# A change to a kernel

A Trainium2 kernel in raw Bass. Each change is traced through the code before it is run; then its result is given, and at the end why.

## The inputs

From the reference program:

~~~python
kernel_name = 'mk_adj_resnorm_d2_adj_512_899bd4'
~~~

The reference program's inputs, by name, type and shape:

~~~text
x: float32 [32, 512, 512]
adj: float32 [512, 512]
L0_gnn_weight: float32 [512, 512]
L0_gnn_bias: float32 [512]
L1_gnn_w_qkv: float32 [512, 1536]
L1_gnn_w_proj: float32 [512, 512]
L1_gnn_b_proj: float32 [512]
L1_gnn_ln_gamma: float32 [512]
L1_gnn_ln_beta: float32 [512]
~~~

## The kernel

This version passes the check below. Parts that the changes do not touch are left out, as marked.

~~~python
from contextlib import ExitStack
import concourse.bass as bass
from concourse import mybir
F32 = mybir.dt.float32
F32R = mybir.dt.float32r
BF16 = mybir.dt.bfloat16
ALU = mybir.AluOpType
ACT = mybir.ActivationFunctionType
P = 128
EPS = 1e-5
MASKED = -1.0e30
def graph_layers(nc, x, adj, w0, b0, wqkv, wproj, bproj, gamma, beta, out):
    B, N, D = x.shape
    T = N // P
    HEAD = 64
    PAIRS = D // (2 * HEAD)
# ... lines 17 to 23 left out
    def f32(ap):
        return ap.bitcast(F32)
    with ExitStack() as whole:
        def keep(name, shape, dt):
            return whole.enter_context(nc.sbuf_tensor(name, shape, dt))
        w_hi = keep("w_hi", [P, 4, T, D], F32R)
        w_lo = keep("w_lo", [P, 4, T, D], F32R)
        mask_bias = keep("mask_bias", [P, T, N], BF16)
        bproj_row = keep("bproj_row", [P, D], F32)
        gamma_row = keep("gamma_row", [P, D], F32)
# ... lines 34 to 39 left out
        psum = [whole.enter_context(nc.psum_tensor(f"bank{i}", [P, 512], F32)) for i in range(8)]
        def load_u_turned(sp, b):
            for j in range(T):
                cols = slice(j * P, (j + 1) * P)
                sp.dma_start(f32(xt_hi[:, :, cols]), uth_dram[b, j]).then_inc(xt_loaded, 16)
                sp.dma_start(f32(xt_lo[:, :, cols]), utl_dram[b, j]).then_inc(xt_loaded, 16)
        with ExitStack() as first:
            def sb(name, shape, dt):
                return first.enter_context(nc.sbuf_tensor(name, shape, dt))
            def sem(name):
                return whole.enter_context(nc.semaphore(name))
# ... lines 51 to 62 left out
            ub = sb("ub", [P, T, D], F32)
# ... lines 64 to 69 left out
            shift = sb("shift", [P, T], F32)
# ... lines 71 to 84 left out
            def load_w(sp, g):
                sp.dma_start(w_in[:, g % T, :], w_dram[g // T][:, g % T, :]).then_inc(w_loaded[g % T], 16)
            with nc.Block() as block:
                @block.sync
                def _(sp):
                    sp.dma_start(adj_in[:], rows(adj)).then_inc(adj_loaded, 16)
                    sp.dma_start(x_in[:], rows(x[0])).then_inc(x_loaded, 16)
                    sp.dma_start(w0_in[:], rows(w0)).then_inc(w0_loaded, 16)
                    sp.dma_start(b0_row[:], b0.partition_broadcast(P)).then_inc(b0_loaded, 16)
                    for g in range(T):
                        load_w(sp, g)
                    for row, src in ((beta_row, beta), (bproj_row, bproj), (gamma_row, gamma)):
                        sp.dma_start(row[:], src.partition_broadcast(P)).then_inc(rows_loaded, 16)
# ... lines 98 to 105 left out
                def _(pe):
                    pe.wait_ge(ident_made, 2)
                    pe.wait_ge(adj_loaded, 16)
                    for m in range(T):
                        for n in range(T):
                            last = pe.transpose(psum[m][:, n * P:(n + 1) * P], adj_in[:, n, m * P:(m + 1) * P],
                                                ident[:])
                        last.then_inc(adj_turned, 1)
                @block.scalar
                def _(act):
                    for m in range(T):
                        act.wait_ge(adj_turned, m + 1)
                        act.activation(adjt_hi[:, m, :], psum[m][:], ACT.Copy).then_inc(adjt_hi_made, 1)
# ... lines 119 to 150 left out
            HALF = P // 2
# ... lines 152 to 158 left out
            def turn_two(pe, b, r):
                for j in range(2):
                    for d in range(T):
                        for i in range(2):
                            h = slice(i * HALF, (i + 1) * HALF)
                            cols = slice((j * T + d) * HALF, (j * T + d + 1) * HALF)
                            last = pe.transpose(turn_bank(b, 2 * r + i)[:, cols],
                                                u[h, 2 * r + j, d * P:(d + 1) * P], ident[h, h])
                            if j == 1 and d == T - 1:
                                last.then_inc(u_turned, 1)
            block = whole.enter_context(nc.Block())
            @block.sync
            def _(sp):
                def store_ut(b, j):
                    cols = slice(j * P, (j + 1) * P)
                    sp.wait_ge(utlo_made, b * 4 + (j // 2 * 2 + 2))
                    sp.dma_start(uth_dram[b, j], f32(ut_hi[:, :, cols])).then_inc(ut_stored[j], 16)
                    sp.dma_start(utl_dram[b, j], f32(ut_lo[:, :, cols])).then_inc(ut_stored[j], 16)
                def store_ub(b):
                    sp.wait_ge(ub_made, b * 4 + 4)
                    sp.dma_start(rows(ub_dram[b]), ub[:]).then_inc(ub_stored, 16)
                def load_x(b):
                    sp.wait_ge(xb_made, b * 4)
                    sp.dma_start(x_in[:], rows(x[b])).then_inc(x_loaded, 16)
                def more_w(first):
                    for g in range(first, first + T):
                        sp.wait_ge(wlo_made, g - 3)
                        load_w(sp, g)
                def batch(b, first=False, last=False):
# ... lines 188 to 195 left out
                    if last:
                        sp.wait_ge(yz_done, b * 8 + 4)
                        for j in range(T):
                            sp.wait_ge(ut_stored[j], 32)
# ... lines 200 to 210 left out
                sp.wait_ge(ub_stored, 16 * B)
                for j in range(T):
                    sp.wait_ge(ut_stored[j], 32 * B)
            @block.gpsimd
            def _(pool):
                def add_beta(b, j, first):
# ... lines 217 to 219 left out
                    pool.tensor_tensor(ub[:, j, :], u[:, j, :], beta_row[:], ALU.add).then_inc(ub_made, 1)
                def add_b0(b, j):
# ... lines 222 to 224 left out
                    pool.tensor_tensor(xb[:, j, :], x_in[:, j, :], b0_row[:], ALU.add).then_inc(xb_made, 1)
# ... lines 226 to 243 left out
            def _(pe):
                def y(b, j, first=False):
                    bank = yz_bank[j]
# ... lines 247 to 249 left out
                    for a, c in ((x_hi, adjt_hi), (x_hi, adjt_lo), (x_lo, adjt_hi)):
                        if j == 0 and c is adjt_hi:
                            pe.wait_ge(xhi_made if a is x_hi else xlo_made, b * 4 + 4)
                        for m in range(T):
# ... lines 254 to 257 left out
                            last = pe.matmul(bank[:], a[:, m, j * P:(j + 1) * P], c[:, m, :],
                                             start=n == 0, stop=n == 11)
                            n += 1
                    last.then_inc(yz_done, 1)
                def z(b, j):
                    bank = yz_bank[j]
                    if isinstance(b, int) and b == 0 and j == 0:
                        pe.wait_ge(w0lo_made, T)
                    for m in range(T):
                        if j == 0:
                            pe.wait_ge(ylo_made, b * 4 + (m + 1))
                        for i, (a, c) in enumerate(((yt_hi, w0_hi), (yt_hi, w0_lo), (yt_lo, w0_hi))):
                            last = pe.matmul(bank[:], a[:, m, j * P:(j + 1) * P], c[:, m, :],
                                             start=m == 0 and i == 0, stop=m == 3 and i == 2)
                    last.then_inc(yz_done, 1)
# ... lines 273 to 291 left out
            def _(act):
                def x_hi_part(b):
                    act.wait_ge(x_loaded, b * 16 + 16)
                    for m in range(T):
                        act.activation(x_hi[:, m, :], x_in[:, m, :], ACT.Copy).then_inc(xhi_made, 1)
                def y_hi_part(b, j):
                    act.wait_ge(yz_done, b * 8 + (j + 1))
                    act.activation(yt_hi[:, j, :], yz_bank[j][:], ACT.Copy).then_inc(yhi_made, 1)
# ... lines 300 to 303 left out
                def ut_hi_part(b, j):
                    act.wait_ge(u_turned, b * 4 + (j // 2 * 2 + 2))
                    if not (isinstance(b, int) and b == 0):
                        for stored in ut_stored[j // 2 * 2:j // 2 * 2 + 2]:
                            act.wait_ge(stored, b * 32)
                    act.activation(ut_part(ut_hi, j), turned_part(b, j), ACT.Copy).then_inc(uthi_made, 1)
                def w0_hi_part():
                    act.wait_ge(w0_loaded, 16)
                    for m in range(T):
                        act.activation(w0_hi[:, m, :], w0_in[:, m, :], ACT.Copy).then_inc(w0hi_made, 1)
# ... lines 314 to 349 left out
            def _(dve):
# ... lines 351 to 373 left out
                def row_shift(b, j):
                    dve.wait_ge(rstd_made, b * 4 + (j + 1))
                    dve.tensor_scalar(shift[:, j:j + 1], mean_var[:, j, 0:1], rstd[:, j:j + 1], -1.0,
                                      ALU.mult, ALU.mult).then_inc(shift_made, 1)
# ... lines 378 to 386 left out
                def w_lo_part(b, g):
                    if isinstance(b, int) and b < 2:
                        g += 8 * b
                        dve.wait_ge(whi_made, g + 1)
                        dve.tensor_tensor(w_lo[:, g // T, g % T, :], w_in[:, g % T, :],
                                          f32(w_hi[:, g // T, g % T, :]), ALU.subtract).then_inc(wlo_made, 1)
# ... lines 393 to 428 left out
        with ExitStack() as second:
            def sb(name, shape, dt):
                return second.enter_context(nc.sbuf_tensor(name, shape, dt))
            def sem(name):
                return second.enter_context(nc.semaphore(name))
# ... lines 434 to 439 left out
            pt_hi = sb("pt_hi", [P, 2, T, N], F32R)
            pt_lo = sb("pt_lo", [P, 2, T, N], F32R)
            ot_hi = sb("ot_hi", [P, PAIRS, N], F32R)
            ot_lo = sb("ot_lo", [P, PAIRS, N], F32R)
            ot = sb("ot", [P, N], F32)
            o = sb("o", [P, T, D], F32)
            ub = [sb(f"ub_row{i}", [P, D], F32) for i in range(2)]
# ... lines 447 to 453 left out
            shift = sb("o_shift", [P, T, 2], F32)
            s_bank, t_bank, o_bank = psum[0:2], psum[2:4], psum[4:6]
            g_bank = psum[6:8] + o_bank
            TOP, BOTTOM = slice(0, HEAD), slice(HEAD, P)
            STEPS = PAIRS * T
# ... lines 459 to 462 left out
            proj_half = sem("proj_half")
            qk_half = sem("qk_half")
            pv_half = sem("pv_half")
            scores_made = sem("scores_made")
            max_found = sem("max_found")
# ... lines 468 to 471 left out
            pthi_made = sem("pthi_made")
            ptlo_made = sem("ptlo_made")
            pv_done = sem("pv_done")
            ot_half = sem("ot_half")
            ot_summed = sem("ot_summed")
            othi_made = sem("othi_made")
            otlo_made = sem("otlo_made")
# ... lines 479 to 484 left out
            proj_done = sem("proj_done")
            o_made = sem("o_made")
# ... lines 487 to 492 left out
            ub_added = sem("ub_added")
            gamma_done = sem("gamma_done")
            t_made = sem("t_made")
            o_added = sem("o_added")
            u_loaded = [sem(f"u_loaded{i}") for i in range(2)]
            last_u_loaded = sem("last_u_loaded")
            u_added = sem("u_added")
            y_made = sem("y_made")
            y_stored = sem("y_stored")
            O_STEP = [7, 7, 8, 9]
            U_STEP = [8, 8, 12, 12]
            Z_STEP = [9, 9, 13, 13]
            G_STEP = [10, 11, 14, 15]
            S_STEP = [11, 12, 15, 16]
            R_STEP = [15, 15, 17, 17]
            assert max(S_STEP) <= max(R_STEP) < 2 * STEPS
            def turned(i):
                return t_bank[i][:].rearrange("p (a m n) -> p a m n", a=2, m=T)
            def turned_into(rows, k, i):
                first = k % T * P + i * HEAD
                return rows[:, :, :, first:first + HEAD]
            def rows_of(b, n):
# ... lines 515 to 520 stand in the diff
                rows = [(b, n) for n in rows_at(k, steps)] if last_part else []
                if not (isinstance(b, int) and b < 2):
                    rows += [(b - 1, n) for n in rows_at(k + STEPS, steps)]
                return rows
            def rows_left(steps):
                return [n for n in range(T) if steps[n] >= STEPS]
            def pair_before(b, group):
                return (b, group - 1) if group > 0 else (b - 1, PAIRS - 1)
            @block.sync
            def _(sp):
                def load_xt(b):
                    sp.wait_ge(v_done, b * 4)
                    load_u_turned(sp, b)
                def load_ub(b, n, free=False):
                    if not free:
                        sp.wait_ge(u_added, b * 4 + (n - 5))
                    sp.dma_start(ub[n % 2][:], ub_dram[b - 1, n * P:(n + 1) * P, :]).then_inc(u_loaded[n % 2], 16)
                def load_last_ub(n):
                    sp.dma_start(rows_of(B, n)[1], ub_dram[B - 1, n * P:(n + 1) * P, :]).then_inc(last_u_loaded, 16)
                def store(b, n):
                    sp.dma_start(out[b - 1, n * P:(n + 1) * P, :], o[:, n, :]).then_inc(y_stored, 16)
                def finish(b, more=True):
                    load_ub(b, 2)
# ... lines 544 to 553 stand in the diff
                load_xt(1)
                with sp.Fori(1, B - 1, 1) as b:
                    load_xt(b + 1)
                    finish(b)
                sp.wait_ge(v_done, B * 4)
                for n in range(T):
                    load_last_ub(n)
                finish(B - 1, more=False)
                for n in range(T):
                    sp.wait_ge(y_made, B * 4 + (n - 3))
                    store(B, n)
                sp.wait_ge(y_stored, 64 * B)
            @block.gpsimd
            def _(pool):
                def normalise(b, k):
                    pool.wait_ge(inv_made, b * STEPS + (k + 1))
                    strip, rest = slice(0, STRIP), slice(STRIP, N)
                    pool.tensor_tensor(probs[:, k % 2, 0, strip], probs[:, k % 2, 0, strip],
                                       inv_sums[:, k % 4, 0:1].to_broadcast((P, STRIP)), ALU.mult)
                    for a, cols in ((0, rest), (1, slice(0, N))):
                        pool.tensor_scalar(probs[:, k % 2, a, cols], probs[:, k % 2, a, cols],
                                           inv_sums[:, k % 4, a:a + 1], 0.0, ALU.mult, ALU.add)\
                            .then_inc(probs_made, 1)
                def power(b, n, i):
                    pool.wait_ge(eps_added[i], b * 4 + (n - 3))
                    pool.tensor_tensor(rstd[:, n, i:i + 1], var_eps[:, n, i:i + 1], half_neg[:], ALU.pow)\
# ... lines 580 to 597 stand in the diff
                        .then_inc(otlo_made, 1)
                def batch(b, last_part=True, more=True):
                    for k in range(STEPS):
                        group, part = divmod(k, T)
                        for n in rows_at(k - 1, O_STEP) if last_part else ():
                            power(b, n, 0)
# ... lines 604 to 613 left out
                        if part == 1 and group != 1 and (last_part or group > 0):
                            ot_lo_part(*pair_before(b, group))
                normalise(0, 0)
                batch(0, last_part=False)
                batch(1)
                with pool.Fori(2, B - 1, 1) as b:
                    batch(b)
# ... lines 621 to 633 stand in the diff
                    pair, n = k // T % PAIRS, k % T
                    if n == 0:
                        pe.wait_ge(qklo_made, (b + k // STEPS) * 8 + (2 * pair + 2))
                    parts = ((q_hi, k_hi), (q_hi, k_lo), (q_lo, k_hi))
                    if not (isinstance(b, int) and b * STEPS + k == 0):
                        pe.wait_ge(max_found, b * 32 + 2 * k)
                    for i, (l, r) in enumerate(parts):
                        if i == 2 and turn_next is not None:
                            ready_to_turn(*turn_next)
                        for a in range(2):
                            h = slice(a * HEAD, (a + 1) * HEAD)
                            last = pe.matmul(s_bank[a][:], l[h, pair, n * P:(n + 1) * P], r[h, pair, :],
                                             start=i == 0, stop=i == 2)
                            if i == 2:
                                last.then_inc(scores_made, 1)
                def ready_to_turn(b, k):
                    pe.wait_ge(probs_made, b * 32 + (2 * k + 2))
                    if not (isinstance(b, int) and b * STEPS + k == 0):
                        pe.wait_ge(ptlo_made, b * 32 + 2 * k)
                def turn(k):
                    for a in range(2):
                        for m in range(T):
                            for i, h in enumerate((TOP, BOTTOM)):
                                cols = slice((a * T + m) * HEAD, (a * T + m + 1) * HEAD)
                                last = pe.transpose(t_bank[i][:, cols], probs[h, k % 2, a, m * P:(m + 1) * P],
# ... lines 659 to 678 stand in the diff
                            elif m == T - 1 and part is (pt_hi, pt_lo)[run]:
                                last.then_inc(pv_half, 1)
                def half_pair(banks, left, right, run, first, end):
                    top = pe.matmul(banks[run][:], left[run][TOP], right[run][TOP], start=run == 0 and first,
                                    stop=run == 1 and end)
                    bottom = pe.matmul(banks[1 - run][:], left[1 - run][BOTTOM], right[1 - run][BOTTOM],
                                       start=run == 0 and first, stop=run == 1 and end)
                    return top, bottom
                def qk_matmuls(b, first, count):
                    begin = isinstance(b, int) and b == 0
                    for g in range(first, first + count):
# ... lines 690 to 692 left out
                        if g % 24 == 0:
# ... lines 694 to 698 left out
                            elif i == 0:
                                if isinstance(b, int) and b == 1:
                                    pe.wait_ge(vlo_made, 2)
                                else:
                                    pe.wait_ge(o_made, b * 4 - 6)
                            elif i == 4:
                                pe.wait_ge(qklo_made, b * 8 + 2)
                            else:
                                pe.wait_ge(ot_summed, b * 8 + (i // 2 - 5))
# ... lines 708 to 714 left out
                        if g % 12 == 11:
                            for piece in pieces:
                                piece.then_inc(qk_done if run else qk_half, 1)
                def v_matmuls(b, first, count):
                    for g in range(first, first + count):
                        n, run, (m, s) = g // 24 * 2, g // 12 % 2, divmod(g % 12, 3)
                        if g % 24 == 0:
# ... lines 722 to 725 left out
                            else:
                                pe.wait_ge(ot_summed, b * 8)
# ... lines 728 to 733 left out
                        if g % 12 == 11:
                            for piece in pieces:
                                piece.then_inc(v_done if run else v_half, 1)
                def project(b, first, count):
                    for g in range(first, first + count):
                        n, run, (p, s) = g // 24 * 2, g // 12 % 2, divmod(g % 12, 3)
                        if g % 24 == 0:
                            if n == 0:
                                pe.wait_ge(otlo_made, b * 4 - 1)
                                if not (isinstance(b, int) and b == B):
                                    pe.wait_ge(vlo_made, b * 4 + 2)
                            elif not (isinstance(b, int) and b == B):
                                pe.wait_ge(ot_summed, b * 8 + 2)
                        elif g % 12 == 0:
                            pe.wait_ge(proj_half, b * 4 + (n - 2))
                        elif g == 9:
                            pe.wait_ge(otlo_made, b * 4)
                        a, c = ((ot_hi, w_hi), (ot_hi, w_lo), (ot_lo, w_hi))[s]
                        pieces = half_pair([g_bank[n], g_bank[n + 1]],
                                           [a[:, p, (n + w) * P:(n + w + 1) * P] for w in range(2)],
                                           [c[:, 3, p, :]] * 2, run, g % 12 == 0, g % 12 == 11)
# ... lines 755 to 760 stand in the diff
                            v_matmuls(b, first, count)
                        elif group == 1 and last_part:
                            project(b, first, count)
                        elif 2 <= group < PAIRS and more:
                            qk_matmuls(b + 1, 48 * (group - 2) + first, count)
                        elif group == PAIRS and more:
# ... lines 767 to 781 left out
                    def low_outputs(b, p, between=None):
                        attend_v(b, p, pt_lo, 1)
                        if between is not None:
                            fill(*between)
                        attend_v(b, p, pt_lo, 0)
# ... lines 787 to 807 left out
                    def last_step(k, group):
# ... lines 809 to 814 left out
                        elif group == 1 and last_part:
                            pe.wait_ge(o_made, b * 4)
                        elif group >= 2 and more:
                            pe.wait_ge(qklo_made, b * 8 + (4 * group + 4))
                        else:
                            pe.wait_ge(ot_summed, b * 8 + 2 * group)
                        attend_v(b, group, pt_hi, 0)
                        if more_fill:
                            fill(group + 1, 6, 2)
                        attend_v(b, group, pt_hi, 1)
# ... lines 825 to 835 stand in the diff
                last_turn(pe, 1)
                qk_matmuls(0, 24, 12)
                pe.wait_ge(l0_res_made, 4 * B)
                scores(0, 0)
# ... lines 840 to 844 left out
                v_matmuls(0, 0, 7)
                ready_to_turn(0, 0)
                v_matmuls(0, 7, 1)
                batch(0, last_part=False)
# ... lines 849 to 855 stand in the diff
                    for a in range(2):
                        act.wait_ge(max_found, b * 32 + (2 * k + a + 1))
                        act.activation(probs[:, k % 2, a, :], probs[:, k % 2, a, :], ACT.Exp,
                                       bias=bias_row[:, k % 4, a:a + 1], scale=-1.0,
                                       accum_out=sums[:, k % 4, a:a + 1]).then_inc(exp_made, 1)
                def pt_hi_part(b, k):
                    act.wait_ge(probs_turned, b * 32 + (2 * k + 2))
                    for i in range(2):
                        act.activation(turned_into(pt_hi, k, i), turned(i), ACT.Copy).then_inc(pthi_made, 1)
# ... lines 865 to 868 left out
                def v_hi_part(b, n):
                    act.wait_ge(v_done, b * 4 + (n // 2 * 2 + 2))
                    act.activation(v[:, n, :, 0, :], g_bank[n][:].rearrange("p (h d) -> p h d", d=HEAD),
                                   ACT.Copy).then_inc(vhi_made, 1)
                def ot_halves(b, p):
                    act.wait_ge(pv_done, b * 8 + (2 * p + 2))
                    if not (isinstance(b, int) and b * PAIRS + p == 0):
# ... lines 876 to 881 stand in the diff
                        act.wait_ge(proj_done, b * 4)
                    act.activation(ot_hi[:, p, :], ot[:], ACT.Copy).then_inc(othi_made, 1)
# ... lines 884 to 890 stand in the diff
                    act.activation(o[:, n, :], rows_of(b, n)[0], ACT.Identity, bias=shift[:, n, 1:2],
                                   scale=rstd[:, n, 1:2]).then_inc(y_made, 1)
                def unit_hi(b, k, i, more):
                    if k // T == 0:
                        v_hi_part(b, i)
                    elif k // T >= 2 and more:
                        qk_hi_part(b + 1, (k // T - 2) * 4 + i)
                def batch(b, last_part=True, more=True):
                    for k in range(STEPS):
# ... lines 900 to 906 stand in the diff
                            ot_halves(*pair_before(b, group))
                        if part in (1, 2):
                            unit_hi(b, k, 2 * part - 2, more)
                            unit_hi(b, k, 2 * part - 1, more)
                        if part == 1 and group != 1 and (last_part or group > 0):
                            ot_hi_part(*pair_before(b, group))
# ... lines 913 to 923 left out
                for i in range(4, 2 * PAIRS):
                    qk_hi_part(0, i)
                for j in range(T):
                    act.wait_ge(l0_ut_stored[j], 32 * B)
                batch(0, last_part=False)
                batch(1)
# ... lines 930 to 939 stand in the diff
            def _(dve):
                def masked_max(b, k, waited=False):
                    if not waited:
                        dve.wait_ge(scores_made, b * 32 + (2 * k + 2))
                    for a in range(2):
                        dve.tensor_tensor_reduce(probs[:, k % 2, a, :], s_bank[a][:], mask_bias[:, k % T, :],
                                                 -SCALE, 3.0e38, ALU.add, ALU.min,
                                                 bias_row[:, k % 4, a:a + 1]).then_inc(max_found, 1)
# ... lines 948 to 955 left out
                def pt_lo_part(b, k):
                    if k % T == 0 and not (isinstance(b, int) and b * STEPS + k == 0):
                        dve.wait_ge(pv_done, b * 8 + k // 2)
                    for i in range(2):
                        dve.wait_ge(pthi_made, b * 32 + (2 * k + i + 1))
                        dve.tensor_tensor(turned_into(pt_lo, k, i), turned(i), f32(turned_into(pt_hi, k, i)),
                                          ALU.subtract).then_inc(ptlo_made, 1)
# ... lines 963 to 967 left out
                def v_lo_part(b, n):
                    dve.wait_ge(vhi_made, b * 4 + (n + 1))
                    dve.tensor_tensor(v[:, n, :, 1, :], g_bank[n][:].rearrange("p (h d) -> p h d", d=HEAD),
                                      f32(v[:, n, :, 0, :]), ALU.subtract).then_inc(vlo_made, 1)
                def ot_sum(b, p):
                    for a in range(2):
# ... lines 974 to 982 stand in the diff
                    dve.wait_ge(stats_made[i], 1)
                    dve.wait_ge(stats_made[i], b * 4 + (n - 3))
                    dve.bn_aggr(mean_var[:, n, i, :], stats[:, n, i, :]).then_inc(mean_made[i], 1)
                    dve.wait_ge(mean_made[i], b * 4 + (n - 3))
                    dve.tensor_scalar(var_eps[:, n, i:i + 1], mean_var[:, n, i, 1:2], EPS, None, ALU.add)\
                        .then_inc(eps_added[i], 1)
                def row_shift(b, n, i):
                    dve.wait_ge(rstd_made[i], b * 4 + (n - 3))
                    dve.tensor_scalar(shift[:, n, i:i + 1], mean_var[:, n, i, 0:1], rstd[:, n, i:i + 1], -1.0,
# ... lines 992 to 998 stand in the diff
                    dve.wait_ge(o_made, b * 4 + (n - 3))
                    statistics(b, n, 0, o[:, n, :])
                def add_layernorm(n):
                    t_row = rows_of(B, n)[0]
                    dve.scalar_tensor_tensor(out=t_row, in0=o[:, n, :], scalar=mean_var[:, n, 0, 0:1],
# ... lines 1004 to 1010 stand in the diff
                    dve.wait_ge(u_added, b * 4 + (n - 3))
                    statistics(b, n, 1, rows_of(b, n)[0])
                def unit_lo(b, k, i, last_part, more):
                    if k // T == 0:
                        v_lo_part(b, i)
                    elif k // T == 1 and last_part:
                        add_bproj(b, i)
# ... lines 1018 to 1029 left out
                def batch(b, last_part=True, more=True):
                    for k in range(STEPS):
                        group, part = divmod(k, T)
                        ahead = k + 2 < STEPS or more
                        if k + 1 < STEPS or more:
                            inverse(b, k + 1, before_max=ahead)
                        if ahead:
                            masked_max(b, k + 2, waited=True)
# ... lines 1038 to 1043 stand in the diff
                        if part in (1, 2):
                            unit_lo(b, k, 2 * part - 2, last_part, more)
                            unit_lo(b, k, 2 * part - 1, last_part, more)
                        if part > 0:
# ... lines 1048 to 1055 left out
                for i in range(4, 2 * PAIRS):
                    qk_lo_part(0, i)
                dve.wait_ge(l0_ub_stored, 16 * B)
                batch(0, last_part=False)
                batch(1)
# ... lines 1061 to 1082 stand in the diff
    import numpy as _np
    import concourse.bacc as _bacc
    from concourse import mybir as _mybir
    from concourse.bass_utils import run_bass_kernel_spmd as _run
# ... lines 1087 to 1097 left out
~~~

## The check

Each version is built for the chip and then run in the instruction-level simulator with its race detector on. The run must end, and the outputs must be finite and agree with the reference within bounds. A version can fail by a data race, a semaphore race, a deadlock, NaN or inf, wrong values, a read of memory that it has not written, or a refusal by the build. The simulator fills memory that was never written with NaN and refuses most reads of bytes that still belong to an earlier tile. The race detector takes semaphore waits and drains, with what follows from them, as order. Queue order serves between TensorE's matmuls and transposes, except in the row-tile case below; on another engine it does not order a compute instruction's write after an earlier compute instruction's read, whatever the distance. It also counts as data races, when nothing orders them, two engines on one PSUM bank and 32-partition quadrant, reads included; two matmuls from different row tiles of one tiling mode into one bank and quadrant; and two Pool instructions in which different Q7 cores both read or both write the same 16 partitions, the cores being counted from each operand's start partition. A wait on an engine's compute instruction covers its earlier compute instructions. Most reads of SBUF or PSUM bytes last written under another tensor's name are refused, padding included.

## Change 1, to the kernel above

~~~diff
--- before.py
+++ after.py
@@ -515,6 +515,10 @@
                 if isinstance(b, int) and b == B:
                     return probs[:, n // 2, n % 2, :], f32(xt_lo[:, n, :])
                 return o[:, n, :], ub[n % 2][:]
+            def last_ub(n):
+                return f32(mask_bias[:, 2 * n:2 * n + 2, :]).rearrange("p t d -> p (t d)")
+            LAST = PAIRS - 1
+            HALVES = (slice(0, N // 2), slice(N // 2, N))
             def rows_at(k, steps):
                 return [n for n in range(T) if steps[n] == k]
             def rows_done(b, k, steps, last_part):
@@ -544,10 +548,12 @@
                     load_ub(b, 3)
                     if more:
                         load_ub(b + 1, 0)
-                    sp.wait_ge(y_made, b * 4)
                     if more:
+                        sp.wait_ge(y_made, b * 4)
                         load_ub(b + 1, 1, free=True)
                     for n in range(T):
+                        if not more:
+                            sp.wait_ge(y_made, b * 4 + (n - 3))
                         store(b, n)
                 load_ub(1, 0, free=True)
                 load_ub(1, 1, free=True)
@@ -580,18 +586,28 @@
                         .then_inc(rstd_made[i], 1)
                 def add_ub(n):
                     pool.wait_ge(last_u_loaded, 64)
-                    pool.wait_ge(o_added, n + 1)
+                    pool.wait_ge(o_added, n - 1)
                     t_row, ub_row = rows_of(B, n)
                     pool.tensor_tensor(t_row, t_row, ub_row, ALU.add).then_inc(u_added, 1)
+                def add_last_ub_row(n):
+                    pool.wait_ge(last_u_loaded, 64)
+                    pool.wait_ge(o_made, B * 4 + (n - 3))
+                    ub_row = rows_of(B, n)[1]
+                    if n == 0:
+                        pool.wait_ge(max_found, 32 * B)
+                    pool.tensor_tensor(last_ub(n), o[:, n, :], ub_row, ALU.add).then_inc(ub_added, 1)
                 def add_ub_row(b, n):
                     pool.wait_ge(u_loaded[n % 2], b * 32 + 16 * (n // 2 - 1))
                     pool.wait_ge(o_made, b * 4 + (n - 3))
                     pool.tensor_tensor(ub[n % 2][:], o[:, n, :], ub[n % 2][:], ALU.add).then_inc(ub_added, 1)
                 def scale_and_add(b, n):
                     pool.wait_ge(z_made, b * 4 + (n - 3))
-                    pool.tensor_tensor(o[:, n, :], o[:, n, :], gamma_row[:], ALU.mult).then_inc(gamma_done, 1)
+                    row, ub_row = rows_of(b, n)
+                    if isinstance(b, int) and b == B:
+                        ub_row = last_ub(n)
+                    pool.tensor_tensor(row, row, gamma_row[:], ALU.mult).then_inc(gamma_done, 1)
                     pool.wait_ge(gamma_done, b * 4 + (n - 3))
-                    pool.tensor_tensor(o[:, n, :], o[:, n, :], ub[n % 2][:], ALU.add).then_inc(u_added, 1)
+                    pool.tensor_tensor(row, row, ub_row, ALU.add).then_inc(u_added, 1)
                 def ot_lo_part(b, p):
                     pool.wait_ge(othi_made, b * 4 + (p + 1))
                     pool.tensor_tensor(ot_lo[:, p, :], ot[:], f32(ot_hi[:, p, :]), ALU.subtract)\
@@ -621,13 +637,18 @@
                 batch(B - 1, more=False)
                 for n in rows_left(R_STEP):
                     power(B - 1, n, 1)
-                for i in range(T + 3):
-                    if i < T:
-                        power(B, i, 0)
-                    if 0 <= i - 1 < T:
-                        add_ub(i - 1)
-                    if 0 <= i - 2 < T:
-                        power(B, i - 2, 1)
+                for n in range(2):
+                    add_last_ub_row(n)
+                    power(B, n, 0)
+                scale_and_add(B, 0)
+                power(B, 2, 0)
+                power(B, 3, 0)
+                scale_and_add(B, 1)
+                add_ub(2)
+                power(B, 0, 1)
+                add_ub(3)
+                for n in range(1, T):
+                    power(B, n, 1)
             @block.tensor
             def _(pe):
                 def scores(b, k, turn_next=None):
@@ -659,20 +680,24 @@
                                                     ident[h, h])
                                 if a == 1 and m == T - 1:
                                     last.then_inc(probs_turned, 1)
-                def attend_v(b, p, part, run):
+                def attend_v(b, p, part, run, half=None):
                     first, end = part is pt_hi and run == 0, part is pt_lo and run == 0
+                    cols = slice(0, N) if half is None else HALVES[half]
+                    bank = s_bank if half == 1 else o_bank
+                    turned_rows = b * 32 + (8 * p + (4 if half == 0 else 8))
+                    runs = b * 16 + (4 * p + (4 if half == 1 else 0))
                     if part is pt_hi and run == 0:
-                        pe.wait_ge(pthi_made, b * 32 + (8 * p + 8))
+                        pe.wait_ge(pthi_made, turned_rows)
                     elif part is pt_hi:
-                        pe.wait_ge(pv_half, b * 16 + (4 * p + 2))
+                        pe.wait_ge(pv_half, runs + 2)
                     elif run == 1:
-                        pe.wait_ge(ptlo_made, b * 32 + (8 * p + 8))
+                        pe.wait_ge(ptlo_made, turned_rows)
                     else:
-                        pe.wait_ge(pv_half, b * 16 + (4 * p + 4))
+                        pe.wait_ge(pv_half, runs + 4)
                     for m in range(T):
                         for a, h in ((run, TOP), (1 - run, BOTTOM)):
                             w = v[h, m, 2 * p + a, :, :].rearrange("p s d -> p (s d)")
-                            last = pe.matmul(o_bank[a][:], w, part[h, a, m, :], start=first and m == 0,
+                            last = pe.matmul(bank[a][:, cols], w, part[h, a, m, cols], start=first and m == 0,
                                              stop=end and m == T - 1)
                             if m == T - 1 and end:
                                 last.then_inc(pv_done, 1)
@@ -755,6 +780,48 @@
                         if g % 12 == 11:
                             for piece in pieces:
                                 piece.then_inc(proj_done if run else proj_half, 1)
+                def last_project(n, run, pairs, first=False, end=False):
+                    for p in pairs:
+                        for a, c in ((ot_hi, w_hi), (ot_hi, w_lo), (ot_lo, w_hi)):
+                            for h, w in ((TOP, run), (BOTTOM, 1 - run)):
+                                last = pe.matmul(g_bank[n + w][:], a[h, p, (n + w) * P:(n + w + 1) * P],
+                                                 c[h, 3, p, :], start=first and p == pairs[0] and c is w_hi and a is ot_hi,
+                                                 stop=end and p == pairs[-1] and a is ot_lo)
+                                if p == pairs[-1] and a is ot_lo:
+                                    last.then_inc(proj_done if end else proj_half, 1)
+                def last_pair(b):
+                    done = 4 * B - 4
+                    turn(13)
+                    pe.wait_ge(o_made, done)
+                    pe.wait_ge(otlo_made, done + 2)
+                    last_project(0, 0, (0, 1), first=True)
+                    ready_to_turn(b, 14)
+                    pe.wait_ge(proj_half, done + 2)
+                    last_project(0, 1, (0, 1))
+                    turn(14)
+                    pe.wait_ge(ot_summed, b * 8 + 2 * LAST)
+                    outputs(b, 0)
+                    ready_to_turn(b, 15)
+                    turn(15)
+                    pe.wait_ge(otlo_made, done + 3)
+                    last_project(0, 1, (2,))
+                    pe.wait_ge(proj_half, done + 6)
+                    last_project(0, 0, (2,))
+                    outputs(b, 1)
+                    pe.wait_ge(otlo_made, 4 * B)
+                    last_project(0, 0, (3,))
+                    pe.wait_ge(proj_half, done + 10)
+                    last_project(0, 1, (3,), end=True)
+                    last_project(2, 0, (0, 1, 2), first=True)
+                    pe.wait_ge(proj_half, done + 12)
+                    last_project(2, 1, (0, 1, 2))
+                    pe.wait_ge(otlo_made, 4 * B + 1)
+                    last_project(2, 1, (3,))
+                    pe.wait_ge(proj_half, done + 16)
+                    last_project(2, 0, (3,), end=True)
+                def outputs(b, half):
+                    for part, run in ((pt_hi, 0), (pt_hi, 1), (pt_lo, 1), (pt_lo, 0)):
+                        attend_v(b, LAST, part, run, half)
                 def batch(b, last_part=True, more=True):
                     def fill(group, first, count):
                         if group == 0:
@@ -825,11 +892,12 @@
                         scores_ahead(k, turn_next=True)
                     for group in range(PAIRS):
                         first_step(T * group, group)
+                        if group == LAST and not more:
+                            last_pair(b)
+                            break
                         second_step(T * group + 1, group)
                         third_step(T * group + 2, group)
                         last_step(T * group + 3, group)
-                    if not more:
-                        low_outputs(b, PAIRS - 1)
                 last_turn(pe, 0)
                 qk_matmuls(0, 0, 12)
                 qk_matmuls(0, 12, 12)
@@ -849,7 +917,6 @@
                 for b in range(1, B - 1):
                     batch(b)
                 batch(B - 1, more=False)
-                project(B, 0, 48)
             @block.scalar
             def _(act):
                 def exponent(b, k):
@@ -876,6 +943,16 @@
                         act.wait_ge(otlo_made, b * 4 + p)
                     act.activation(ot[0:HEAD, :], o_bank[0][HEAD:P, :], ACT.Copy).then_inc(ot_half, 1)
                     act.activation(ot[HEAD:P, :], o_bank[1][0:HEAD, :], ACT.Copy).then_inc(ot_half, 1)
+                def last_ot_halves(half):
+                    act.wait_ge(pv_done, B * 8 + 2 * half)
+                    if half == 0:
+                        act.wait_ge(otlo_made, B * 4 - 1)
+                    cols, bank = HALVES[half], (o_bank, s_bank)[half]
+                    act.activation(ot[0:HEAD, cols], bank[0][HEAD:P, cols], ACT.Copy).then_inc(ot_half, 1)
+                    act.activation(ot[HEAD:P, cols], bank[1][0:HEAD, cols], ACT.Copy).then_inc(ot_half, 1)
+                def last_ot_hi(half):
+                    act.wait_ge(ot_summed, B * 8 + 2 * half)
+                    act.activation(ot_hi[:, LAST, HALVES[half]], ot[:, HALVES[half]], ACT.Copy).then_inc(othi_made, 1)
                 def ot_hi_part(b, p):
                     act.wait_ge(ot_summed, b * 8 + (2 * p + 2))
                     if p == 0 and not (isinstance(b, int) and b == 0):
@@ -884,7 +961,7 @@
                 def scaled(b, n):
                     act.wait_ge(shift_made[0], b * 4 + (n - 3))
                     act.wait_ge(ub_added, b * 4 + (n - 3))
-                    act.activation(o[:, n, :], o[:, n, :], ACT.Identity, bias=shift[:, n, 0:1],
+                    act.activation(rows_of(b, n)[0], o[:, n, :], ACT.Identity, bias=shift[:, n, 0:1],
                                    scale=rstd[:, n, 0:1]).then_inc(z_made, 1)
                 def result(b, n):
                     act.wait_ge(shift_made[1], b * 4 + (n - 3))
@@ -900,7 +977,11 @@
                         group, part = divmod(k, T)
                         if part == 3 and group == 1:
                             ot_hi_part(b, 0)
+                        if k == STEPS - 1 and not more:
+                            last_ot_halves(0)
                         pt_hi_part(b, k)
+                        if k == STEPS - 1 and not more:
+                            last_ot_hi(0)
                         if k + 2 < STEPS or more:
                             exponent(b, k + 2)
                         if part == 0 and (last_part or group > 0):
@@ -930,10 +1011,12 @@
                 with act.Fori(2, B - 1, 1) as b:
                     batch(b)
                 batch(B - 1, more=False)
-                ot_halves(B - 1, PAIRS - 1)
-                ot_hi_part(B - 1, PAIRS - 1)
+                last_ot_halves(1)
+                last_ot_hi(1)
                 for n in rows_left(R_STEP):
                     result(B - 1, n)
+                for n in range(2):
+                    scaled(B, n)
                 for n in range(T):
                     result(B, n)
             @block.vector
@@ -974,9 +1057,16 @@
                         dve.wait_ge(ot_half, b * 8 + (2 * p + a + 1))
                         h = slice(a * HEAD, (a + 1) * HEAD)
                         dve.tensor_tensor(ot[h, :], o_bank[a][h, :], ot[h, :], ALU.add).then_inc(ot_summed, 1)
-                def last_ot_lo():
-                    dve.wait_ge(othi_made, 4 * B)
-                    dve.tensor_tensor(ot_lo[:, PAIRS - 1, :], ot[:], f32(ot_hi[:, PAIRS - 1, :]), ALU.subtract)\
+                def last_ot_sum(half):
+                    cols, bank = HALVES[half], (o_bank, s_bank)[half]
+                    for a in range(2):
+                        dve.wait_ge(ot_half, B * 8 + (2 * half + a - 1))
+                        h = slice(a * HEAD, (a + 1) * HEAD)
+                        dve.tensor_tensor(ot[h, cols], bank[a][h, cols], ot[h, cols], ALU.add).then_inc(ot_summed, 1)
+                def last_ot_lo(half):
+                    cols = HALVES[half]
+                    dve.wait_ge(othi_made, 4 * B + half)
+                    dve.tensor_tensor(ot_lo[:, LAST, cols], ot[:, cols], f32(ot_hi[:, LAST, cols]), ALU.subtract)\
                         .then_inc(otlo_made, 1)
                 def statistics(b, n, i, rows_of):
                     dve.bn_stats(stats[:, n, i, :], rows_of).then_inc(stats_made[i], 1)
@@ -992,7 +1082,10 @@
                                       ALU.mult, ALU.mult).then_inc(shift_made[i], 1)
                 def add_bproj(b, n):
                     dve.wait_ge(proj_done, b * 4 + (n // 2 * 2 - 2))
-                    if n == 0 and not (isinstance(b, int) and b == 1):
+                    if isinstance(b, int) and b == B:
+                        if n % 2 == 0:
+                            dve.wait_ge(y_stored, b * 64 - 96 + 16 * n)
+                    elif n == 0 and not (isinstance(b, int) and b == 1):
                         dve.wait_ge(y_stored, b * 64 - 64)
                     dve.tensor_tensor(o[:, n, :], g_bank[n][:], bproj_row[:], ALU.add).then_inc(o_made, 1)
                 def first_statistics(b, n):
@@ -1004,7 +1097,7 @@
                                              in1=gamma_row[:], op0=ALU.subtract, op1=ALU.mult)\
                         .then_inc(t_made, 1)
                     dve.wait_ge(rstd_made[0], B * 4 + (n - 3))
-                    dve.wait_ge(t_made, n + 1)
+                    dve.wait_ge(t_made, n - 1)
                     dve.scalar_tensor_tensor(out=t_row, in0=t_row, scalar=rstd[:, n, 0:1], in1=o[:, n, :],
                                              op0=ALU.mult, op1=ALU.add).then_inc(o_added, 1)
                 def last_statistics(b, n):
@@ -1038,6 +1131,9 @@
                         if part == 0:
                             rows_statistics(b, k, last_part)
                         pt_lo_part(b, k)
+                        if k == STEPS - 1 and not more:
+                            last_ot_sum(0)
+                            last_ot_lo(0)
                         if part == 0 and (last_part or group > 0):
                             ot_sum(*pair_before(b, group))
                         rows_shifts(b, k, last_part)
@@ -1061,22 +1157,27 @@
                 with dve.Fori(2, B - 1, 1) as b:
                     batch(b)
                 batch(B - 1, more=False)
+                last_ot_sum(1)
                 for n in rows_left(S_STEP):
                     last_statistics(B - 1, n)
-                ot_sum(B - 1, PAIRS - 1)
+                last_ot_lo(1)
                 for n in rows_left(R_STEP):
                     row_shift(B - 1, n, 1)
-                last_ot_lo()
-                for i in range(T + 3):
-                    if i < T:
-                        add_bproj(B, i)
-                        first_statistics(B, i)
-                    if 0 <= i - 1 < T:
-                        add_layernorm(i - 1)
-                    if 0 <= i - 2 < T:
-                        last_statistics(B, i - 2)
-                    if 0 <= i - 3 < T:
-                        row_shift(B, i - 3, 1)
+                for n in range(2):
+                    add_bproj(B, n)
+                    first_statistics(B, n)
+                for n in range(2):
+                    row_shift(B, n, 0)
+                for n in range(2, T):
+                    add_bproj(B, n)
+                    first_statistics(B, n)
+                for n in range(2, T):
+                    add_layernorm(n)
+                for n in range(T):
+                    last_statistics(B, n)
+                    if n > 0:
+                        row_shift(B, n - 1, 1)
+                row_shift(B, T - 1, 1)
 _INS = ["x", "adj", "L0_gnn_weight", "L0_gnn_bias", "L1_gnn_w_qkv", "L1_gnn_w_proj", "L1_gnn_b_proj",
         "L1_gnn_ln_gamma", "L1_gnn_ln_beta"]
 def kernel(**inputs):
~~~

### Trace

1. Hunks in order.
   - `last_ub(n)`: float32 view of `mask_bias`; `LAST`, `HALVES`.
   - `finish`: with `more=False`, each store waits on its own `y_made` value.
   - Pool: `add_last_ub_row`, `scale_and_add` through `rows_of`, smaller `o_added` counts, new tail.
   - PE: `attend_v` gains column halves, half 1 in `s_bank`.
   - PE: `last_project`, `last_pair`, `outputs`; last `low_outputs` and `project(B, 0, 48)` removed.
   - ACT: `last_ot_halves`, `last_ot_hi`, `scaled` into `rows_of`.
   - DVE: `last_ot_sum`, `last_ot_lo(half)`, a split `y_stored` wait in `add_bproj`, new tail.

2. Shapes. T=4, PAIRS=4, STEPS=16, N=D=512. `mask_bias[:, 2n:2n+2, :]` is 2×512 bf16, 2048 bytes, so 512 float32 per partition. Rows n=0 and 1 cover the whole buffer without overlap. Is the mask still being read? Pool waits `max_found, 32 * B` at n=0, the count after the last `masked_max`; n=1 follows that wait. `scale_and_add` reads these bytes after `z_made`, whose ACT producer waited on `ub_added`. Both uses are ordered, under one tensor name.

3. `attend_v` counts, b=B-1, p=3. Half 0 waits `pthi_made` and `ptlo_made` at 32b+28, which is steps 12 and 13, columns 0 to 255. Half 1 waits 32b+32. `pv_half` goes 16b+12, +2, +4 in half 0, and half 1 starts from `runs` = 16b+16. Each swap of row tile between the two banks follows a `pv_half` wait that covers the earlier run, so no two row tiles meet in one bank. `pv_done` goes 8B-2, 8B, 8B+2, matching `B * 8 + 2 * half`.

4. Could half 1 overwrite scores in `s_bank` that DVE still reads? `ready_to_turn(b, 15)` waits `probs_made` 32b+32, made by normalising after ACT's exponent, which waits `max_found`. The score read is finished. Half 0 in `o_bank` waits `ot_summed` 8b+6, pair 2's last sum.

5. The half chain. `ot_half` starts at 8B-2; `last_ot_sum` waits 8B-1, 8B, then 8B+1, 8B+2. `ot_summed` reaches 8B, then 8B+2. `othi_made` reaches 4B, then 4B+1; `otlo_made` the same. Pool and DVE both increment `otlo_made`: can DVE satisfy a wait meant for Pool's pair 2? `last_ot_halves(0)` first waits 4B-1, so DVE's increment follows Pool's.

6. `last_project` counts, starting from done=4B-4: +2, wait +2, +4, then pair 2 run 1 gives +6, wait +6, run 0 gives +8, pair 3 run 0 gives +10, wait +10, run 1 ends with `proj_done` 4B-2. For n=2: +12, wait, +14, +16, wait, and `proj_done` 4B. These match `b * 4 + (n // 2 * 2 - 2)`. Banks 6 and 7 are free by `o_made, done`. Banks 4 and 5 are reused for n=2 after `otlo_made` 4B, behind the sums that read them.

7. Is there a cycle? PE issues `outputs(b, 0)` before `turn(15)`; ACT at k=15 waits for that output, then does `pt_hi_part(15)`; DVE does `pt_lo_part(15)`, then sums, then `last_ot_lo(0)` after ACT's `last_ot_hi(0)`. PE needs `otlo_made` 4B only after `outputs(b, 1)`. No cycle in the printed lines. The bodies of `first_step` and `scores_ahead` are left out, so whether scores 15 are issued by step 12 is not shown.

8. Tail on Pool. `power(B, 0, 0)` feeds DVE's `row_shift(B, 0, 0)`, ACT's `scaled(B, 0)` and Pool's `scale_and_add(B, 0)`. `power(B, 2, 0)` waits on DVE's statistics of row 2, which DVE reaches after shifts 0 and 1. `o_added` and `t_made` now count only rows 2 and 3: n-1 gives 1 and 2. `u_added` keeps row order 0, 1, 2, 3. This closes.

9. The stores. `add_bproj(B, 0)` writes `o[:, 0, :]`, which `store(B-1, 0)` reads by DMA. Its wait is now `b * 64 - 96 + 16 * n` = 64B-96 for n=0; n=1 adds no wait. All stores increment the one semaphore `y_stored` by 16. Before this batch's stores it stands at 64(B-2) = 64B-128, so the wait asks for 32 more: two stores' worth. Do those 32 have to come from stores 0 and 1?

10. When may stores 2 and 3 be in flight? SP does `wait_ge(y_made, b * 4 + (n - 3))`, then `store(b, n)`, with no completion wait between stores. `R_STEP` is [15, 15, 17, 17], so rows 2 and 3 get `row_shift(B - 1, n, 1)` on DVE just before `add_bproj(B, 0)`. ACT's `result(B - 1, 2)` and `result(B - 1, 3)` depend on those shifts, not on `add_bproj` or on stores 0 and 1 landing. SP may therefore issue stores 2 and 3 while 0 and 1 are in flight, before DVE's wait passes.

11. Does queue order save it? All four stores are on SP. The Trainium skill's DMA page says a transfer spreads over up to 16 engines that finish independently, completion is not FIFO per issuing engine, and two DMAs in flight on one semaphore can fill each other's counts. So 32 can be made of increments from stores 2 and 3 with part of store 0 or 1 outstanding. The wait is met by different increments, and DVE could overwrite `o` rows still being read.

12. The old wait, `b * 64 - 64`, took the total of all four stores, which no mixture could reach early. The n=2 wait, 64B-64, is still a total: `store(B, n)` needs a later `y_made`. Only the 64B-96 wait is partial. The surrounding code separates `ut_stored[j]` and `u_loaded[i]`, one semaphore per slot.

13. Weighing. Counts, banks and column halves close on the printed lines. The fault is the partial wait on `y_stored` with up to four stores in flight. The first report is expected to be a semaphore race at that wait; the matching write-after-read on `o` is its consequence. The residual doubt is whether that overlap is flagged, and the unseen scores order.

Verdict before the run: it fails with a semaphore race (chance of passing: 22 in 100).

### Result

The version failed with a semaphore race.

~~~text
SemaphoreRace: SP (I-1541) increments semaphore 185:y_stored from 1952 to 1968 and is not ordered after DVE (I-34775)'s wait for it >= 1952, which can be met by SP (I-1537) (incremented it to 1936), SP (I-1539) (incremented it to 1952) and also by SP (I-1539) (incremented it to 1952) and this update: on hardware the wait may pass after either.
~~~

## Trying a fix

Steps 9 to 11 found it: B is 32, DVE's `b * 64 - 96 + 16 * n` asks 1952, and SP I-1541, `store(B - 1, 2)`, is free to increment `y_stored` early. It must follow stores 0 and 1's increments, so SP waits for those.

~~~diff
--- before.py
+++ after.py
@@ -555,4 +555,6 @@
                         if not more:
                             sp.wait_ge(y_made, b * 4 + (n - 3))
+                            if n == 2:
+                                sp.wait_ge(y_stored, b * 64 - 32)
                         store(b, n)
                 load_ub(1, 0, free=True)
~~~

With b = B - 1 the new wait is 64B - 96, which only stores 0 and 1 can complete at that point; stores 2 and 3 then follow every counted increment. The early DVE wait remains split. No cycle arises, because those two stores are already issued and depend on nothing later. The n = 2 wait takes all four stores. The remaining risk is a later fault in the rewritten tail or in left-out lines. Chance of passing: 86 in 100.

The patched version passed the check.

The run confirms that ordering stores 2 and 3 behind the first two removes the reported race, and that no other fault then shows in the check; the patched version was not run on a chip. The patch cures the fault and keeps DVE's split wait. It gives up the overlap of stores 2 and 3 with stores 0 and 1; a semaphore of their own for the first two stores would keep it.

## Why change 1 failed

An increment that a wait did not count is safe if it is ordered after that wait or after the increments that the wait counted; store 2's was ordered after neither. Before the change, the wait took the total of all four stores, which no subset reaches.

The rule is the race detector's, and the Trainium skill's DMA page supports it. By that page a chip is exposed too: `add_bproj(B, 0)` could overwrite an `o` row still being stored (not run).

The trace in hindsight. The forecast before the run was right: step 9 found the partial wait, step 10 showed stores 2 and 3 free to issue, and step 11 gave the rule. Step 13's doubt whether the overlap is flagged is settled by the message, which names store 2's increment. Step 4's link from `probs_made` back to ACT's exponent passes through left-out lines, and step 7 says the order of scores 15 is not shown. The patched version, which leaves those parts alone, passes the check.

To carry over. When a wait counts only some of the DMAs that increment one semaphore, check whether another DMA can increment it without being ordered after the wait or after the increments that the wait counts; if so, give the counted ones their own semaphore, or issue the other one only after that wait or after a wait for the counted ones.
